# Deeper row ring with relocated output staging, and a reordered VectorE schedule in the token, mixing and expert phases

A Trainium2 kernel in raw Bass, reviewed for correctness before it was run.

## The reference

~~~python
import numpy as np
import jax
import jax.numpy as jnp
def _softmax(x, axis=-1):
    return jax.nn.softmax(x, axis=axis)
def _gelu(x):
    return jax.nn.gelu(x, approximate=True)
def _silu(x):
    return jax.nn.silu(x)
def _sigmoid(x):
    return jax.nn.sigmoid(x)
def _layernorm(x, axis=-1, eps=1e-05):
    m = jnp.mean(x, axis=axis, keepdims=True)
    v = jnp.var(x, axis=axis, keepdims=True)
    return (x - m) / jnp.sqrt(v + eps)
def _scatter_add(tgt, idx, src, axis=0):
    return tgt.at[idx].add(src)
def _segment_sum(src, seg, n):
    return jax.ops.segment_sum(src, seg, n)
kernel_name = 'mk_audio_tower_d1_tok_audfeat1024_r4_abd26c'
def setup_inputs(seed: int=0):
    np.random.seed(seed)
    _w = jnp.asarray
    def _rec_inputs():
        import jax
        import jax.numpy as jnp
        _rk = jax.random.key(seed)
        x = -0.000125008 + 0.999885 * jax.random.normal(jax.random.fold_in(_rk, 1), (16, 2048, 64), jnp.float32)
        return x
    x = _rec_inputs()
    def _L0_tok_setup():
        import jax, jax.numpy as jnp
        import numpy as np
        PATCH_LEN = 16
        STRIDE = 8
        D_MODEL = 256
        INPUT_DIM = 64
        B, L = (64, 2048)
        PATCH_DIM = INPUT_DIM * PATCH_LEN
        EPS = 1e-05
        def _patchify(x):
            n_patches = (L - PATCH_LEN) // STRIDE + 1
            starts = jnp.arange(n_patches) * STRIDE
            idx = starts[:, None] + jnp.arange(PATCH_LEN)
            patches = x[:, idx, :]
            patches = jnp.transpose(patches, (0, 1, 3, 2))
            return patches.reshape(x.shape[0], n_patches, PATCH_DIM)
        key = jax.random.key(seed)
        k1, k2, k3 = jax.random.split(key, 3)
        x = jax.random.normal(k1, (B, L, INPUT_DIM), dtype=jnp.float32)
        W = jax.random.normal(k2, (PATCH_DIM, D_MODEL), dtype=jnp.float32) / np.sqrt(PATCH_DIM)
        b = jnp.zeros((D_MODEL,), dtype=jnp.float32)
        gamma = jnp.ones((PATCH_DIM,), dtype=jnp.float32)
        beta = jnp.zeros((PATCH_DIM,), dtype=jnp.float32)
        return {'x': x, 'W': W, 'b': b, 'gamma': gamma, 'beta': beta}
    _L0_tok_all = _L0_tok_setup()
    _L0_tok_in = {k: v for k, v in _L0_tok_all.items() if k in ('W', 'b', 'gamma', 'beta')}
    del _L0_tok_all
    def _L0_attn_setup():
        import jax, jax.numpy as jnp
        import numpy as np
        import math
        B, S, D, H, DH = (4, 512, 256, 8, 64)
        SCALE = 1.0 / math.sqrt(DH)
        EPS = 1e-08
        def _xavier(key, shape, gain):
            std = gain * np.sqrt(2.0 / (shape[0] + shape[1]))
            return (jax.random.normal(key, shape, jnp.float32) * std).astype(jnp.float32)
        def _stable_lse(a, b):
            m = jnp.maximum(a, b)
            return m + jnp.log1p(jnp.exp(-jnp.abs(a - b)))
        key = jax.random.key(seed)
        ks = jax.random.split(key, 7)
        return {'x': jax.random.normal(ks[0], (B, S, D), jnp.float32), 'W_q': _xavier(ks[1], (H * DH, D), 0.1), 'W_k': _xavier(ks[2], (H * DH, D), 0.1), 'W_v': _xavier(ks[3], (D, D), 1.0), 'W_alpha_w': jax.random.normal(ks[4], (H * DH, D), jnp.float32) * 0.01, 'W_alpha_b': jnp.ones((H * DH,), jnp.float32), 'W_o': _xavier(ks[5], (D, D), 0.1)}
    _L0_attn_all = _L0_attn_setup()
    _L0_attn_in = {k: v for k, v in _L0_attn_all.items() if k in ('W_q', 'W_k', 'W_v', 'W_alpha_w', 'W_alpha_b', 'W_o')}
    del _L0_attn_all
    def _L0_ffn_setup():
        import jax, jax.numpy as jnp
        import numpy as np
        B, T, E, C, H, G = (2, 512, 8, 256, 512, 16)
        key = jax.random.key(seed)
        ks = jax.random.split(key, 7)
        return {'hidden_states': jax.random.normal(ks[0], (B, T, C), jnp.float32), 'w_red': jax.random.normal(ks[1], (C, G), jnp.float32) * 0.02, 'wg': jax.random.normal(ks[2], (E, G), jnp.float32), 'W1': jax.random.normal(ks[3], (E, C, H), jnp.float32) * 0.02, 'b1': jax.random.normal(ks[4], (E, H), jnp.float32) * 0.02, 'W2': jax.random.normal(ks[5], (E, H, C), jnp.float32) * 0.02, 'b2': jax.random.normal(ks[6], (E, C), jnp.float32) * 0.02}
    _L0_ffn_all = _L0_ffn_setup()
    _L0_ffn_in = {k: v for k, v in _L0_ffn_all.items() if k in ('w_red', 'wg', 'W1', 'b1', 'W2', 'b2')}
    del _L0_ffn_all
    return {'x': x, 'L0_tok_W': _L0_tok_in['W'], 'L0_tok_b': _L0_tok_in['b'], 'L0_tok_gamma': _L0_tok_in['gamma'], 'L0_tok_beta': _L0_tok_in['beta'], 'L0_attn_W_q': _L0_attn_in['W_q'], 'L0_attn_W_k': _L0_attn_in['W_k'], 'L0_attn_W_v': _L0_attn_in['W_v'], 'L0_attn_W_alpha_w': _L0_attn_in['W_alpha_w'], 'L0_attn_W_alpha_b': _L0_attn_in['W_alpha_b'], 'L0_attn_W_o': _L0_attn_in['W_o'], 'L0_ffn_w_red': _L0_ffn_in['w_red'], 'L0_ffn_wg': _L0_ffn_in['wg'], 'L0_ffn_W1': _L0_ffn_in['W1'], 'L0_ffn_b1': _L0_ffn_in['b1'], 'L0_ffn_W2': _L0_ffn_in['W2'], 'L0_ffn_b2': _L0_ffn_in['b2']}
def reference(x, L0_tok_W, L0_tok_b, L0_tok_gamma, L0_tok_beta, L0_attn_W_q, L0_attn_W_k, L0_attn_W_v, L0_attn_W_alpha_w, L0_attn_W_alpha_b, L0_attn_W_o, L0_ffn_w_red, L0_ffn_wg, L0_ffn_W1, L0_ffn_b1, L0_ffn_W2, L0_ffn_b2):
    import jax
    import jax.numpy as jnp
    def _L0_tok_ref(x, W, b, gamma, beta):
        import jax, jax.numpy as jnp
        import numpy as np
        PATCH_LEN = 16
        STRIDE = 8
        D_MODEL = 256
        INPUT_DIM = 64
        B, L = (64, 2048)
        PATCH_DIM = INPUT_DIM * PATCH_LEN
        EPS = 1e-05
        def _patchify(x):
            n_patches = (L - PATCH_LEN) // STRIDE + 1
            starts = jnp.arange(n_patches) * STRIDE
            idx = starts[:, None] + jnp.arange(PATCH_LEN)
            patches = x[:, idx, :]
            patches = jnp.transpose(patches, (0, 1, 3, 2))
            return patches.reshape(x.shape[0], n_patches, PATCH_DIM)
        p = _patchify(x)
        mu = jnp.mean(p, axis=-1, keepdims=True)
        var = jnp.mean(jnp.square(p - mu), axis=-1, keepdims=True)
        p_norm = (p - mu) * jax.lax.rsqrt(var + EPS) * gamma + beta
        return jnp.einsum('bnk,kd->bnd', p_norm, W) + b
    def _L0_attn_ref(x, W_q, W_k, W_v, W_alpha_w, W_alpha_b, W_o):
        import jax, jax.numpy as jnp
        import numpy as np
        import math
        B, S, D, H, DH = (4, 512, 256, 8, 64)
        SCALE = 1.0 / math.sqrt(DH)
        EPS = 1e-08
        def _xavier(key, shape, gain):
            std = gain * np.sqrt(2.0 / (shape[0] + shape[1]))
            return (jax.random.normal(key, shape, jnp.float32) * std).astype(jnp.float32)
        def _stable_lse(a, b):
            m = jnp.maximum(a, b)
            return m + jnp.log1p(jnp.exp(-jnp.abs(a - b)))
        Bx, Sx, _ = x.shape
        q = (x @ W_q.T).reshape(Bx, Sx, H, DH)
        k = (x @ W_k.T).reshape(Bx, Sx, H, DH)
        v = x @ W_v.T
        b = (q * k).sum(-1) * SCALE
        alpha = (x @ W_alpha_w.T + W_alpha_b).reshape(Bx, Sx, H, DH)
        a = -jax.nn.softplus(alpha).sum(-1)
        vs = jnp.sign(v)
        vs = jnp.where(vs == 0, jnp.ones_like(vs), vs)
        vl = jnp.log(jnp.abs(v) + EPS)
        ln0 = b[:, 0]
        nm0 = b[:, 0, :, None] + vl[:, 0, None, :]
        sg0 = jnp.broadcast_to(vs[:, 0, None, :], nm0.shape)
        y0 = (sg0 * jnp.exp(nm0 - ln0[..., None])).sum(-2)
        def step(carry, inp):
            ln, nm, sg = carry
            a_t, b_t, vl_t, vs_t = inp
            ln = _stable_lse(a_t + ln, b_t)
            dec = a_t[..., None] + nm
            new = b_t[..., None] + vl_t[:, None, :]
            m = jnp.maximum(dec, new)
            ssum = sg * jnp.exp(dec - m) + vs_t[:, None, :] * jnp.exp(new - m)
            nsg = jnp.sign(ssum)
            nsg = jnp.where(nsg == 0, jnp.ones_like(nsg), nsg)
            nm = m + jnp.log(jnp.abs(ssum) + EPS)
            y = (nsg * jnp.exp(nm - ln[..., None])).sum(-2)
            return ((ln, nm, nsg), y)
        xs = (jnp.moveaxis(a[:, 1:], 1, 0), jnp.moveaxis(b[:, 1:], 1, 0), jnp.moveaxis(vl[:, 1:], 1, 0), jnp.moveaxis(vs[:, 1:], 1, 0))
        _, ys = jax.lax.scan(step, (ln0, nm0, sg0), xs)
        y = jnp.concatenate([y0[:, None, :], jnp.moveaxis(ys, 0, 1)], axis=1)
        return y @ W_o.T
    def _L0_ffn_ref(hidden_states, w_red, wg, W1, b1, W2, b2):
        import jax, jax.numpy as jnp
        import numpy as np
        B, T, E, C, H, G = (2, 512, 8, 256, 512, 16)
        b, t, c = hidden_states.shape
        x = hidden_states.reshape(-1, c)
        x_red = x @ w_red
        wg_n = wg / jnp.maximum(jnp.linalg.norm(wg, axis=1, keepdims=True), 0.0001)
        logits = x_red @ wg_n.T
        gates = jax.nn.softmax(logits, axis=1)
        scores = jnp.max(gates, axis=1)
        idx = jnp.argmax(gates, axis=1)
        h = jnp.einsum('nc,ech->neh', x, W1) + b1[None]
        h = jnp.take_along_axis(h, idx[:, None, None], axis=1)[:, 0, :]
        h = jax.nn.gelu(h, approximate=False)
        o = jnp.einsum('nh,ehc->nec', h, W2) + b2[None]
        o = jnp.take_along_axis(o, idx[:, None, None], axis=1)[:, 0, :]
        o = o * scores[:, None]
        return o.reshape(b, t, c)
    h = _L0_tok_ref(x, L0_tok_W, L0_tok_b, L0_tok_gamma, L0_tok_beta)
    h = h + _L0_attn_ref(_layernorm(h, axis=-1), L0_attn_W_q, L0_attn_W_k, L0_attn_W_v, L0_attn_W_alpha_w, L0_attn_W_alpha_b, L0_attn_W_o)
    h = h + _L0_ffn_ref(_layernorm(h, axis=-1), L0_ffn_w_red, L0_ffn_wg, L0_ffn_W1, L0_ffn_b1, L0_ffn_W2, L0_ffn_b2)
    return h
_drawn_inputs = setup_inputs
def setup_inputs(seed=0):
    import zlib
    import numpy as np
    out = dict(_drawn_inputs(seed))
    spreads = {'L0_tok_b': (0.0, 0.1),
     'L0_tok_gamma': (1.0, 0.2),
     'L0_tok_beta': (0.0, 0.1),
     'L0_attn_W_alpha_b': (1.0, 0.6)}
    factors = {'L0_attn_W_q': 64.0,
     'L0_attn_W_k': 64.0,
     'L0_ffn_w_red': 5.156,
     'L0_ffn_wg': 5.201,
     'L0_ffn_W1': 5.155,
     'L0_ffn_b1': 8.0,
     'L0_ffn_W2': 5.01,
     'L0_ffn_b2': 8.0,
     'L0_attn_W_alpha_w': 4.801}
    for name, (base, spread) in spreads.items():
        noise = np.random.default_rng([zlib.crc32(name.encode()), seed]).standard_normal(out[name].shape)
        drawn = base * np.exp(spread * noise) if base else spread * noise
        out[name] = jnp.asarray(drawn.astype(out[name].dtype))
    for name, factor in factors.items():
        out[name] = (out[name] * factor).astype(out[name].dtype)
    return out
~~~

## The kernel before

This version passed the check below.

Parts that the change does not touch are left out, as marked.

~~~python
from contextlib import ExitStack
import numpy as np
import concourse.bass as bass
from concourse import mybir
F32 = mybir.dt.float32
F16 = mybir.dt.float16
I32 = mybir.dt.int32
U32 = mybir.dt.uint32
ALU = mybir.AluOpType
ACT = mybir.ActivationFunctionType
AX = mybir.AxisListType.X
P = 128
B, L, DIN = 16, 2048, 64
STRIDE, PATCH = 8, 16
GROUP = STRIDE * DIN
NG = L // STRIDE
NTOK = (L - PATCH) // STRIDE + 1
KG = GROUP // P
KC = 2 * KG
D = 256
DC = D // P
HEADS, DH = 8, 64
HD = HEADS * DH
E, FF = 8, 512
FC = FF // P
TILES = 2 * B
CH = 32
NCH = 2 * P // CH
CT = P // CH
ROWC = D + 4
SLOTS = (B * NTOK + E * (P - 1)) // P
RING = 4
ROUNDS, REST = divmod(SLOTS, RING)
LN_EPS = 1e-5
V_EPS = 1e-8
NEG = -1.0e30
OUT_OF_RANGE = 1 << 20
WS = 64.0
SPAN = CH + 1
class Steps:
    def __init__(self, engine, sem, per):
        self.engine, self.sem, self.per = engine, sem, per
    def begin(self, n):
        self.base, self.done = n * self.per, 0
    def step(self, instruction):
        instruction.then_inc(self.sem, 1)
        self.done += 1
    def settle(self, hold=lambda engine, value: value):
        self.engine.wait_ge(self.sem, hold(self.engine, self.base + self.done))
    def end(self):
        assert self.done == self.per, (self.done, self.per)
def build(nc, x, tok_W, tok_b, tok_gamma, tok_beta, W_q, W_k, W_v, W_aw, W_ab, W_o,
          w_red, wg, W1, b1, W2, b2, out):
    with ExitStack() as ctx:
        def sb(name, shape, dt=F32):
            return ctx.enter_context(nc.sbuf_tensor(name, shape, dt))
        def sem(name):
            return ctx.enter_context(nc.semaphore(name))
        routed = nc.dram_tensor("routed_rows", [SLOTS * P, ROWC], F32, kind="Internal").ap()
        routed_tiles = routed.rearrange("(i p) c -> i p c", p=P)
        out_rows = out.rearrange("b n d -> (b n) d")
        banks = ctx.enter_context(nc.psum_tensor("banks", [P, 8, 512], F32))
# ... lines 63 to 141 left out
        at = 0
        def over(cols):
            nonlocal at
            at += cols
            assert at <= TILES * D
            return flat[:, at - cols:at]
        lg = over(256).rearrange("p (t e) -> p t e", e=E)
        oh = over(256).rearrange("p (t e) -> p t e", e=E)
        t8 = over(256).rearrange("p (t e) -> p t e", e=E)
        tot = over(256).rearrange("p (t e) -> p t e", e=E)
        cum = over(256).rearrange("p (t e) -> p t e", e=E)
        zer = over(256)
        cmp8 = over(SLOTS * E).rearrange("p (i e) -> p i e", e=E)
        rt = over(32 * 4)
        mx, mw, sumexp, posf = (rt[:, 32 * i:32 * i + 32] for i in range(4))
        r8 = over(8 * 4)
        ntile, tend, tstart, _ = (r8[:, 8 * i:8 * i + 8] for i in range(4))
        slotf = over(SLOTS)
        posi = over(32).bitcast(I32)
        sloti = over(SLOTS).bitcast(I32)
        b2w = over(E * D).rearrange("p (e d) -> p e d", e=E)
        xr = over(RING * ROWC).rearrange("p (w c) -> p w c", w=RING)
        xnD = over(D)
        xh = over(D // 2).bitcast(F16).rearrange("p (c t) -> p c t", c=DC)
        xl = over(D // 2).bitcast(F16).rearrange("p (c t) -> p c t", c=DC)
        gel = over(FF).rearrange("p (f t) -> p f t", f=FC)
        gh = over(FF // 2).bitcast(F16).rearrange("p (f t) -> p f t", f=FC)
        gl = over(FF // 2).bitcast(F16).rearrange("p (f t) -> p f t", f=FC)
        yt = over(D)
        yo = over(RING * D).rearrange("p (w d) -> p w d", w=RING)
        valid = sb("valid", [P, TILES])
        pad_pos = sb("pad_pos", [P, TILES])
        rank_w = sb("rank_w", [P, E])
        thr = sb("thr", [P, 32])
        slot_no = sb("slot_no", [P, SLOTS])
        ii = sb("ii", [P, 64], I32)
        oid = sb("oid", [P, RING], I32)
        wred_sb = sb("wred_sb", [P, DC, 16])
        wg_sb = sb("wg_sb", [E, 16])
        wg_sq = sb("wg_sq", [E, 16])
        wg_norm = sb("wg_norm", [E, 2])
        router_T = sb("router_T", [16, D + E])
        tokc = sb("tokc", [P, D])
        tok_b_wide = sb("tok_b_wide", [P, D])
        raw = flat[:, 0:16 * D].rearrange("p (o c) -> p o c", c=D)
        names = """consts consts2 const_steps const_steps_p init_out wload wraw_ready misc_in tok_w_in wsplit_hi wsplit_lo
            beta_wide_ready bias_ready gamma_done colsum_ready tokprep
            router_norm router_root router_steps router_prep router_t router_weights router_mm router_done
            x_in xt_ready xt_evac gst_done gst_steps tok_done h_done ln_steps var_ready rstd_ready xn_ready
            xnt_ready xhi_done xlo_done q_ready k_ready al_ready q_copied qk_done al_copied act_steps
            ln_done sp_steps sp_done vt_ready u_steps u_done vh_done vl_done vo_ready vo_copied
            w_in w_hi w_lo
            ba_ready gate_steps gate_exp gate_args lam_done lam_b lam_q lb_zero
            lb_ready lb_used es_steps es_ready l_ready l_copied out_ready h2_done h2_steps var2_ready rstd2_ready
            xn2_ready t2_ready t2_evac lg_done qb_ready q_done
            r_steps r_args r_exp oh_ready counts route_ready b2_in scattered
            row_in_0 row_in_1 row_in_2 row_in_3 xd_ready xdt_ready xdh_done xdl_done m1_ready gelu_done g_steps g_done
            m2_ready yt_done y_steps y_done y_out_0 y_out_1 y_out_2 y_out_3""".split()
        s = {n: sem(n) for n in names}
        def bank(i, n=512):
            return banks[:, i, 0:n]
        def apart(engine, value):
            if not isinstance(value, int):
                value = engine.snap(engine.to_reg(value))
            engine.wait_ge(s["consts"], 1)
            return value
        block = ctx.enter_context(nc.Block())
        @block.sync
        def _(sp_):
            for m, w in enumerate((W_q, W_k, W_aw)):
                sp_.dma_start(raw[:, 4 * m:4 * m + 4, :], w.rearrange("(o p) c -> p o c", p=P)).then_inc(s["wraw_ready"], 16)
            sp_.dma_start(raw[:, 12:14, :], W_v.rearrange("(o p) c -> p o c", p=P)).then_inc(s["wraw_ready"], 16)
            sp_.dma_start(raw[:, 14:16, :], W_o.rearrange("(o p) c -> p o c", p=P)).then_inc(s["wraw_ready"], 16)
            def load_x(b):
                if not (isinstance(b, int) and b == 0):
                    sp_.wait_ge(s["xt_ready"], 2 * b)
                    sp_.wait_ge(s["gst_done"], b)
                sp_.dma_start(xg, x[b].rearrange("(j g r) c -> g j (r c)", j=2, r=STRIDE)).then_inc(s["x_in"], 16)
            def load_expert_part(n):
# ... lines 221 to 251 left out
            for c in range(NCH):
                sp_.dma_start(lamB[c:c + 1, :, :, 1:SPAN], late["lam"][:, CH * c:CH * c + CH]).then_inc(s["lam_b"], 16)
            sp_.wait_ge(s["lg_done"], TILES)
            sp_.dma_start(b2w, b2.partition_broadcast(P)).then_inc(s["b2_in"], 16)
            sp_.wait_ge(s["scattered"], 16 * TILES)
            def load_rows(i, w, first=False):
                if not first:
                    sp_.wait_ge(s["y_done"], i - RING + 1)
                sp_.dma_start(xr[:, w, :], routed_tiles[i]).then_inc(s[f"row_in_{w}"], 16)
            for w in range(RING):
# ... lines 262 to 268 left out
        def _(pe):
# ... lines 270 to 293 left out
            for c in range(DC):
                tr(banks[0:16, 2, c * P:c * P + P], wred_sb[:, c, :], ident[:])
            tr(banks[0:16, 2, D:D + E], wg_sb[:, :], ident[0:E, 0:E]).then_inc(s["router_t"], 1)
            pe.wait_ge(s["router_weights"], 1)
            for c in range(DC):
                mm(banks[:, 3, c * E:c * E + E], router_T[:, c * P:c * P + P], router_T[:, D:D + E], start=True, stop=True)
            tr(banks[:, 3, 64:64 + E * FC], b1_sb[:], ident[0:E * FC, 0:E * FC]).then_inc(s["router_mm"], 1)
            def transpose_x(b, j):
                if j == 0:
# ... lines 303 to 363 left out
            def project_out(b):
# ... lines 365 to 370 left out
                last.then_inc(s["vo_ready"], 1)
            def step(b, first=False, ahead=2):
                if ahead >= 1:
                    tokenise(b + 1, 0)
# ... lines 375 to 406 left out
            def spread_chunk(p, k):
                t = 4 * p + k
                if not (isinstance(p, int) and t < 2):
                    pe.wait_ge(s["lb_used"], apart(pe, t - 1))
                mm(banks[:, k % 2, 0:HEADS * SPAN], sel_chunk[:, k % 2, :],
                   lamB[:, 2 * p + k // 2].rearrange("p h s -> p (h s)"), start=True, stop=True).then_inc(s["lb_ready"], 1)
            def spread_heads(p):
                if not (isinstance(p, int) and p == 0):
                    pe.wait_ge(s["q_done"], apart(pe, p))
                mm(bank(5, 2 * P), sel_head[:], lamQ[:, p, :], start=True, stop=True).then_inc(s["qb_ready"], 1)
            def chunk_ends(p):
                pe.wait_ge(s["es_ready"], 4 * p + 4)
                if not (isinstance(p, int) and p == 0):
                    pe.wait_ge(s["l_copied"], p)
                for k in range(4):
                    last = mm(bank(4, D), ends[:, k, :], vo[:, 4 * p + k, :], start=(k == 0), stop=(k == 3))
                last.then_inc(s["l_ready"], 1)
            def mix(p, k):
                t = 4 * p + k
# ... lines 426 to 432 left out
                mm(bank(2 + k % 2, D), qst[64 * b2_:64 * b2_ + 64, j * P:j * P + P], lst[64 * b2_:64 * b2_ + 64, :],
                   start=False, stop=True).then_inc(s["out_ready"], 1)
            def transpose_xn2(t, w):
                pe.wait_ge(s["xn2_ready"], t + 1)
                if not (isinstance(t, int) and t == 0):
                    pe.wait_ge(s["t2_evac"], t)
# ... lines 439 to 441 left out
            def logits(t, w):
# ... lines 443 to 446 left out
                last.then_inc(s["lg_done"], 1)
            def pair(p, ahead=True):
                chunk_ends(p)
                for k in range(4):
# ... lines 451 to 482 left out
            def transpose_rows(i):
                pe.wait_ge(s["xd_ready"], i + 1)
                if not (isinstance(i, int) and i == 0):
                    pe.wait_ge(s["xdl_done"], i)
                for c in range(DC):
                    last = tr(bank(2)[:, c * P:c * P + P], xnD[:, c * P:c * P + P], ident[:])
                last.then_inc(s["xdt_ready"], 1)
            def up(i):
                e = pe.value_load(sloti[0:1, bass.ds(i, 1)], min_val=0, max_val=E - 1)
                pe.wait_ge(s["xdl_done"], i + 1)
                for f in range(FC):
                    if f % 2 == 0 and not (isinstance(i, int) and i == 0):
                        pe.wait_ge(s["gelu_done"], FC * i - 2 + f)
                    n = 0
                    for c in range(DC):
# ... lines 498 to 502 left out
                    if f % 2:
                        last.then_inc(s["m1_ready"], 1)
                return e
            def down(i):
                e = pe.value_load(sloti[0:1, bass.ds(i, 1)], min_val=0, max_val=E - 1)
                pe.wait_ge(s["g_done"], i + 1)
                if not (isinstance(i, int) and i == 0):
                    pe.wait_ge(s["yt_done"], i)
                n = 0
                for f in range(FC):
                    for a, r_ in ((gh, w2h), (gh, w2l), (gl, w2h)):
                        last = mm(bank(3, D), a[:, f, :], r_[:, bass.ds(e * FC + f, 1), :].rearrange("p a b -> p (a b)"),
                                  start=(n == 0), stop=(n == 3 * FC - 1))
                        n += 1
                last.then_inc(s["m2_ready"], 1)
            pe.wait_ge(s["route_ready"], 1)
            transpose_rows(0)
# ... lines 520 to 532 left out
        def _(act):
# ... lines 534 to 583 left out
            def split_expert(n):
                act.wait_ge(s["w_in"], 32 * n + 32)
                af(w1h[:, n, :], stage1[:], ACT.Copy).then_inc(s["w_hi"], 1)
                af(w2h[:, bass.ds(2 * n, 2), :].rearrange("p q d -> p (q d)"), stage2[:], ACT.Copy).then_inc(s["w_hi"], 1)
            def step(b, first=False, ahead=2):
                if not first:
                    split_v(b - 1)
# ... lines 591 to 619 left out
            for r in range(8):
                act.dma_start(lamQ[:, r, :], late["lam"][16 * r:16 * r + 16, :]).then_inc(s["lam_q"], 16)
            def keep_ends(p):
                act.wait_ge(s["l_ready"], p + 1)
                af(lst[:], bank(4, D), ACT.Copy).then_inc(s["l_copied"], 1)
            def keep_xT2(t, w):
# ... lines 626 to 640 left out
            def split_rows(i):
                act.wait_ge(s["xdt_ready"], i + 1)
                if not (isinstance(i, int) and i == 0):
                    act.wait_ge(s["m1_ready"], 2 * i)
                af(xh.rearrange("p c t -> p (c t)"), bank(2, D), ACT.Copy).then_inc(s["xdh_done"], 1)
            split_rows(0)
            def slot(i, last=False):
                e = act.value_load(sloti[0:1, bass.ds(i, 1)], min_val=0, max_val=E - 1)
                if not (isinstance(i, int) and i == 0):
                    act.wait_ge(s["g_done"], i)
                for f in range(FC):
                    if f == FC - 1 and not last:
                        split_rows(i + 1)
                    if f % 2 == 0:
                        act.wait_ge(s["m1_ready"], 2 * i + 1 + f // 2)
                    af(gel[:, f, :], banks[:, f // 2, (f % 2) * P:(f % 2) * P + P], ACT.Gelu,
                       bias=b1t[:, bass.ds(e, 1), f:f + 1].rearrange("p a b -> p (a b)")).then_inc(s["gelu_done"], 1)
            slot(0)
            with act.Fori(1, SLOTS - 1) as i:
# ... lines 660 to 662 left out
        def _(dve):
            tt, ts, stt = nc.vector.tensor_tensor, nc.vector.tensor_scalar, nc.vector.scalar_tensor_tensor
            copy, reduce, scan = nc.vector.tensor_copy, nc.vector.tensor_reduce, nc.vector.tensor_tensor_scan
            def wide(ap, shape):
                return ap.unsqueeze(2).to_broadcast(shape)
            def repeated(ap, shape):
                return ap.unsqueeze(1).to_broadcast(shape)
            def weights_lo(n, dst):
                dve.wait_ge(s["wsplit_hi"], n + 1)
                hi, lo = dst
                stt(lo, bank(n), WS, hi, ALU.mult, ALU.subtract).then_inc(s["wsplit_lo"], 1)
            dve.wait_ge(s["consts"], 1)
            dve.wait_ge(s["tok_w_in"], 96)
# ... lines 676 to 681 left out
            prep.settle()
            copy(beta_wide, wide(bet[:], [P, KC, P])).then_inc(s["beta_wide_ready"], 1)
            dve.wait_ge(s["misc_in"], 16 * 5)
            prep.step(tt(wg_sq[:], wg_sb[:], wg_sb[:], ALU.mult))
            prep.settle()
            reduce(wg_norm[:, 0:1], wg_sq[:], AX, ALU.add).then_inc(s["router_norm"], 1)
            for n in range(8):
                m, c = n // 2, n % 2
# ... lines 690 to 698 left out
            prep.settle()
            ts(wg_sb[:], wg_sb[:], wg_norm[:, 0:1], None, ALU.mult).then_inc(s["router_prep"], 1)
            dve.wait_ge(s["bias_ready"], 1)
            tt(wtok, wtok, wide(gam[:], [P, KC, D]), ALU.mult).then_inc(s["gamma_done"], 1)
            dve.wait_ge(s["router_t"], 1)
            copy(router_T[:], banks[0:16, 2, 0:D + E]).then_inc(s["router_weights"], 1)
            tt(tok_bias[:], bank(0, D), tok_b_wide[:], ALU.add).then_inc(s["const_steps"], 1)
            nc.vector.memset(gT[:, :, 2 * P:2 * P + 1], 0.0).then_inc(s["const_steps"], 1)
            dve.wait_ge(s["router_mm"], 1)
            copy(b1t[:].rearrange("p e f -> p (e f)"), banks[:, 3, 64:64 + E * FC]).then_inc(s["const_steps"], 1)
            copy(wrg[:].rearrange("p c e -> p (c e)"), banks[:, 3, 0:DC * E]).then_inc(s["router_done"], 1)
            dve.wait_ge(s["colsum_ready"], 1)
            copy(colsum[:], bank(1, D)).then_inc(s["tokprep"], 1)
            prep.step(nc.vector.memset(ends[:], 0.0))
            prep.end()
# ... lines 714 to 717 left out
            def group_stats(b):
# ... lines 719 to 725 left out
                gsteps.step(nc.vector.bn_aggr(gst[:, 0, :], gst6[:, 0, :]))
                nc.vector.bn_aggr(gst[:, 1, :], gst6[:, 1, :]).then_inc(s["gst_done"], 1)
                gsteps.end()
            def normalise(b, j):
# ... lines 730 to 737 left out
                lsteps.settle()
                stt(sm[:, 4:5], sm[:, 3:4], sm[:, 3:4], sm[:, 2:3], ALU.mult, ALU.add).then_inc(s["var_ready"], 1)
                dve.wait_ge(s["rstd_ready"], 2 * t + 1)
                lsteps.step(stt(sm[:, 6:7], sm[:, 0:1], -0.5, sm[:, 5:6], ALU.mult, ALU.mult))
# ... lines 742 to 744 left out
                h = rows[:, bass.ds(t, 1), 0:D].rearrange("p a b -> p (a b)")
                stt(h, bank(2 + j, D), sm[:, 5:6], tokc[:], ALU.mult, ALU.add).then_inc(s["h_done"], 1)
                dve.wait_ge(s["h_done"], apart(dve, t + 1))
                lsteps.step(nc.vector.bn_stats(lst6[:], h))
# ... lines 749 to 751 left out
                lsteps.end()
                ts(sm[:, 7:8], sm[:, 10:11], LN_EPS, None, ALU.add).then_inc(s["var_ready"], 1)
                dve.wait_ge(s["rstd_ready"], 2 * t + 2)
                if not (isinstance(b, int) and b == 0):
                    dve.wait_ge(s["xnt_ready"], b)
                ts(xn[:, j, :], h, sm[:, 9:10], sm[:, 8:9], ALU.subtract, ALU.mult).then_inc(s["xn_ready"], 1)
            def split_xn(b):
                dve.wait_ge(s["xhi_done"], b + 1)
                if not (isinstance(b, int) and b == 0):
                    dve.wait_ge(s["vt_ready"], b)
                tt(xnT_l[:].rearrange("p c t -> p (c t)"), bank(1), xnT_h[:].rearrange("p c t -> p (c t)"),
                   ALU.subtract).then_inc(s["xlo_done"], 1)
            def gate_b(b, j):
                t = 2 * b + j
                dve.wait_ge(s["k_ready"], t + 1)
                dve.wait_ge(s["q_copied"], t + 1)
                stt(qk, bank(5), DH ** -0.5 / (WS * WS), q_sb, ALU.mult, ALU.mult).then_inc(s["qk_done"], 1)
                dve.wait_ge(s["qk_done"], t + 1)
                reduce(bsum[:, j, bass.ds(b * HEADS, HEADS)], qk.rearrange("p (h d) -> p h d", h=HEADS), AX, ALU.add)
            def alpha(b, j, first=False):
                t = 2 * b + j
                dve.wait_ge(s["al_ready"], t + 1)
                if not (first and j == 0):
                    dve.wait_ge(s["sp_done"], t)
                stt(al, bank(6), 1.0 / WS, alpha_bias[:], ALU.mult, ALU.add).then_inc(s["al_copied"], 1)
            def gate_a(b, j):
                t = 2 * b + j
# ... lines 779 to 787 left out
            def guard_v(b):
                usteps.begin(b)
                dve.wait_ge(s["vt_ready"], b + 1)
                if not (isinstance(b, int) and b == 0):
                    dve.wait_ge(s["vh_done"], b)
                usteps.step(ts(flat_u, bank(7), 0.0, 2 * V_EPS, ALU.is_ge, ALU.mult))
                usteps.settle()
                usteps.end()
                stt(flat_u, bank(7), 1.0 / WS, flat_u, ALU.mult, ALU.add).then_inc(s["u_done"], 1)
            def split_v(b):
                dve.wait_ge(s["vh_done"], b + 1)
                dve.wait_ge(s["u_done"], b + 1)
                if not (isinstance(b, int) and b == 0):
                    dve.wait_ge(s["vo_ready"], b)
                stt(vT_l[:].rearrange("p c t -> p (c t)"), flat_u, V_EPS, vT_h[:].rearrange("p c t -> p (c t)"),
                    ALU.subtract, ALU.subtract).then_inc(s["vl_done"], 1)
            def step(b, first=False, ahead=2):
                if not first:
                    split_v(b - 1)
                if ahead >= 1:
                    normalise(b + 1, 0)
                    normalise(b + 1, 1)
                if ahead >= 2:
                    group_stats(b + 2)
                alpha(b, 0, first)
                gate_b(b, 0)
                gate_a(b, 0)
                alpha(b, 1)
                gate_b(b, 1)
                guard_v(b)
                gate_a(b, 1)
                if ahead >= 1:
                    split_xn(b + 1)
            group_stats(0)
            normalise(0, 0)
            normalise(0, 1)
            group_stats(1)
            split_xn(0)
            step(0, first=True)
            with dve.Fori(1, B - 2) as b:
                step(b)
            step(B - 2, ahead=1)
            step(B - 1, ahead=0)
            split_v(B - 1)
            T = 2 * P
            gate = Steps(dve, s["gate_steps"], 9)
            gate.begin(0)
            dve.wait_ge(s["ba_ready"], 1)
            dve.wait_ge(s["tok_done"], TILES)
            dve.wait_ge(s["al_ready"], TILES)
            gate.step(copy(late["bT"], bank(0, T)))
            gate.step(ts(late["aT"], bank(1, T), -1.0, None, ALU.mult))
            gate.step(nc.vector.memset(late["m"][:, 0:1], NEG))
            gate.step(nc.vector.memset(late["r"][:, 0:1], 0.0))
            nc.vector.memset(lamB[:, :, :, 0:1], 0.0).then_inc(s["lb_zero"], 1)
            gate.settle()
            gate.step(scan(late["m"][:, 1:T + 1], late["aT"], late["bT"], NEG, ALU.add, ALU.max))
            gate.settle()
            gate.step(tt(late["ea"], late["aT"], late["m"][:, 0:T], ALU.add))
            gate.settle()
            tt(late["ea"], late["ea"], late["m"][:, 1:T + 1], ALU.subtract).then_inc(s["gate_args"], 1)
            tt(late["eb"], late["bT"], late["m"][:, 1:T + 1], ALU.subtract).then_inc(s["gate_args"], 1)
            dve.wait_ge(s["gate_exp"], 2)
            gate.step(scan(late["r"][:, 1:T + 1], late["ea"], late["eb"], 0.0, ALU.mult, ALU.add))
            gate.settle()
            gate.step(nc.vector.reciprocal(late["bT"], late["r"][:, 1:T + 1]))
            gate.step(tt(late["ea"], late["ea"], late["r"][:, 0:T], ALU.mult))
            gate.settle()
            gate.end()
            tt(late["lam"], late["ea"], late["bT"], ALU.mult).then_inc(s["lam_done"], 1)
            esteps = Steps(dve, s["es_steps"], 2)
            hsteps = Steps(dve, s["h2_steps"], 3)
            def chunk_decays(p, k):
                t = 4 * p + k
                first = isinstance(p, int) and p == 0
                esteps.begin(t)
                dve.wait_ge(s["lb_ready"], t + 1)
                scan(resp[:, 0:HEADS, :].rearrange("p h s -> p (h s)"), decay_in[:].rearrange("p h s -> p (h s)"),
                     banks[:, k % 2, 0:HEADS * SPAN], 0.0, ALU.add, ALU.mult).then_inc(s["lb_used"], 1)
                dve.wait_ge(s["lb_used"], t + 1)
                esteps.step(reduce(wsum[:], resp[:, :, 1:SPAN].rearrange("p h s -> p s h"), AX, ALU.add))
                if not first:
                    dve.wait_ge(s["l_ready"], p)
                col = 64 * (k // 2) + CH * (k % 2)
                end = resp[:, 0:HEADS, CH:SPAN].rearrange("p h s -> p (h s)")
                esteps.step(stt(ends[:, k, col:col + CH].rearrange("p (c h) -> p c h", c=CT),
                                repeated(end, [P, CT, HEADS]), last_row[:], mask4[:], ALU.add, ALU.mult))
                esteps.settle()
                esteps.end()
                if not first:
                    dve.wait_ge(s["out_ready"], t - 3)
                tt(wbd[:, k, :].rearrange("p (c s) -> p c s", c=CT), repeated(wsum[:], [P, CT, CH]), chunk_mask[:],
                   ALU.mult).then_inc(s["es_ready"], 1)
            def head_decays(p):
                dve.wait_ge(s["qb_ready"], p + 1)
                if not (isinstance(p, int) and p == 0):
                    dve.wait_ge(s["out_ready"], 4 * p)
                scan(qst[:], head_state_in[:], bank(5, T), 0.0, ALU.add, ALU.mult).then_inc(s["q_done"], 1)
            def residual(p, k):
                t = 4 * p + k
                hsteps.begin(t)
                row = rows[:, bass.ds(t, 1), :].rearrange("p a b -> p (a b)")
                dve.wait_ge(s["out_ready"], t + 1)
                tt(row[:, 0:D], bank(2 + k % 2, D), row[:, 0:D], ALU.add).then_inc(s["h2_done"], 1)
                dve.wait_ge(s["h2_done"], apart(dve, t + 1))
                hsteps.step(nc.vector.bn_stats(lst6[:], row[:, 0:D]))
                hsteps.settle(apart)
                mean, rstd = (sm[:, 2 * (k % 2) + n:2 * (k % 2) + n + 1] for n in range(2))
                hsteps.step(nc.vector.bn_aggr(sm[:, 2 * (k % 2):2 * (k % 2) + 2], lst6[:]))
                hsteps.settle()
                hsteps.step(ts(rstd, rstd, LN_EPS, None, ALU.add))
                hsteps.end()
                dve.wait_ge(s["rstd2_ready"], t + 1)
                if not (isinstance(p, int) and t < 2):
                    dve.wait_ge(s["t2_ready"], t - 1)
                ts(xn2[:, k % 2, :], row[:, 0:D], mean, rstd, ALU.subtract, ALU.mult).then_inc(s["xn2_ready"], 1)
                copy(row[:, D + 1:D + 3], sm[:, 2 * (k % 2):2 * (k % 2) + 2])
            def pair(p, ahead=True):
                for k in range(4):
                    if ahead:
                        chunk_decays(p + 1, k)
                    residual(p, k)
                if ahead:
                    head_decays(p + 1)
            dve.wait_ge(s["router_steps"], 8)
            dve.wait_ge(s["consts2"], 1)
            head_decays(0)
            for k in range(4):
                chunk_decays(0, k)
            pair(0)
            with dve.Fori(1, 7) as p:
                pair(p)
            pair(7, ahead=False)
            T8 = [P, TILES, E]
            r = Steps(dve, s["r_steps"], 32)
            r.begin(0)
            dve.wait_ge(s["lg_done"], TILES)
            r.step(copy(lg.rearrange("p t e -> p (t e)"), bank(7, TILES * E)))
            r.step(nc.vector.memset(zer, 0.0))
            r.settle()
            r.step(reduce(mx, lg, AX, ALU.max))
            r.settle()
            tt(t8, lg, wide(mx, T8), ALU.subtract).then_inc(s["r_args"], 1)
            r.step(tt(oh, lg, wide(mx, T8), ALU.is_ge))
            r.settle()
            r.step(tt(oh, oh, repeated(rank_w[:], T8), ALU.mult))
            r.settle()
            r.step(reduce(mw, oh, AX, ALU.max))
            r.settle()
            r.step(tt(oh, repeated(rank_w[:], T8), wide(mw, T8), ALU.is_equal))
            r.settle()
            tt(oh, oh, wide(valid[:], T8), ALU.mult).then_inc(s["oh_ready"], 1)
            dve.wait_ge(s["r_exp"], 1)
            r.step(reduce(sumexp, t8, AX, ALU.add))
# ... lines 942 to 977 left out
            r.end()
            copy(sloti, slotf).then_inc(s["route_ready"], 1)
            dve.wait_ge(s["route_ready"], 1)
            dve.wait_ge(s["b2_in"], 16)
            gsplit = Steps(dve, s["g_steps"], 1)
            ysteps = Steps(dve, s["y_steps"], 1)
            def norm_rows(i, w, g):
                dve.wait_ge(s[f"row_in_{w}"], 16 * g + 16)
                if not (isinstance(i, int) and i == 0):
                    dve.wait_ge(s["xdt_ready"], i)
                ts(xnD, xr[:, w, 0:D], xr[:, w, D + 1:D + 2], xr[:, w, D + 2:D + 3], ALU.subtract,
                   ALU.mult).then_inc(s["xd_ready"], 1)
            def split_rows(i):
                dve.wait_ge(s["xdh_done"], i + 1)
                if not (isinstance(i, int) and i == 0):
                    dve.wait_ge(s["m1_ready"], 2 * i)
                tt(xl.rearrange("p c t -> p (c t)"), bank(2, D), xh.rearrange("p c t -> p (c t)"),
                   ALU.subtract).then_inc(s["xdl_done"], 1)
            def split_gelu(i):
                gsplit.begin(i)
                dve.wait_ge(s["gelu_done"], FC * (i + 1))
                if not (isinstance(i, int) and i == 0):
                    dve.wait_ge(s["m2_ready"], i)
                gsplit.step(copy(gh.rearrange("p f t -> p (f t)"), gel.rearrange("p f t -> p (f t)")))
                gsplit.settle()
                gsplit.end()
                tt(gl.rearrange("p f t -> p (f t)"), gel.rearrange("p f t -> p (f t)"),
                   gh.rearrange("p f t -> p (f t)"), ALU.subtract).then_inc(s["g_done"], 1)
            def finish(i, w, g):
                e = dve.value_load(sloti[0:1, bass.ds(i, 1)], min_val=0, max_val=E - 1)
                ysteps.begin(i)
                dve.wait_ge(s["m2_ready"], i + 1)
                tt(yt, bank(3, D), b2w[:, bass.ds(e, 1), :].rearrange("p a b -> p (a b)"), ALU.add).then_inc(s["yt_done"], 1)
                dve.wait_ge(s["yt_done"], i + 1)
                if not (isinstance(i, int) and i < RING):
                    dve.wait_ge(s[f"y_out_{w}"], 16 * g)
                ysteps.step(stt(yo[:, w, :], yt, xr[:, w, D:D + 1], xr[:, w, 0:D], ALU.mult, ALU.add))
                ysteps.end()
                copy(oid[:, w:w + 1], xr[:, w, D + 3:D + 4].bitcast(I32)).then_inc(s["y_done"], 1)
            def slots(g, count=RING, first=False, last=False):
                for w in range(count):
                    i = RING * g + w
                    if not (first and w == 0):
                        finish(i - 1, (w - 1) % RING, g - 1 if w == 0 else g)
                    if not (last and w == count - 1):
                        split_rows(i + 1)
                    if not (last and w >= count - 2):
                        norm_rows(i + 2, (w + 2) % RING, g if w + 2 < RING else g + 1)
                    split_gelu(i)
            norm_rows(0, 0, 0)
            split_rows(0)
            norm_rows(1, 1, 0)
            slots(0, first=True)
            with dve.Fori(1, ROUNDS) as g:
                slots(g)
            slots(ROUNDS, REST, last=True)
            finish(SLOTS - 1, REST - 1, ROUNDS)
        @block.gpsimd
        def _(pool):
            g = nc.gpsimd
            ptt = g.tensor_tensor
            made = Steps(pool, s["const_steps_p"], 1000)
            made.begin(0)
            def clear(ap, value=0.0):
                made.step(g.memset(ap, value))
            def select(ap, pattern, base, cm, op, fill):
                made.settle()
                made.step(g.affine_select(out=ap, in_=ap, pattern=pattern, compare_op=op, fill=fill, base=base,
                                          channel_multiplier=cm))
            NE, GE = ALU.not_equal, ALU.is_ge
            for ap in (ident, shift, corner):
# ... lines 1049 to 1097 left out
            def roots(b, j):
                t = 2 * b + j
                for n, (src, dst) in enumerate(((4, 5), (7, 8))):
                    pool.wait_ge(s["var_ready"], 2 * t + n + 1)
                    ptt(sm[:, dst:dst + 1], sm[:, src:src + 1], minus_half[:], ALU.pow).then_inc(s["rstd_ready"], 1)
            def expert_lo(n):
                pool.wait_ge(s["w_hi"], apart(pool, 2 * n + 1))
                ptt(w1l[:, n, :], stage1[:], w1h[:, n, :], ALU.subtract).then_inc(s["w_lo"], 1)
                pool.wait_ge(s["w_hi"], apart(pool, 2 * n + 2))
                two = lambda w: w[:, bass.ds(2 * n, 2), :].rearrange("p q d -> p (q d)")
                ptt(two(w2l), stage2[:], two(w2h), ALU.subtract).then_inc(s["w_lo"], 1)
            roots(0, 0)
            roots(0, 1)
# ... lines 1111 to 1115 left out
            def root2(t, w):
                pool.wait_ge(s["h2_steps"], 3 * t + 3)
                ptt(sm[:, 2 * w + 1:2 * w + 2], sm[:, 2 * w + 1:2 * w + 2], minus_half[:], ALU.pow).then_inc(s["rstd2_ready"], 1)
            with pool.Fori(0, TILES // 2) as h:
                root2(2 * h, 0)
# ... lines 1121 to 1127 left out
            def store(i, w):
                pool.wait_ge(s["y_done"], apart(pool, i + 1))
                pool.indirect_dma_start(out_rows, bass.IndirectOffsetOnAxis(ap=oid[:, w:w + 1].bitcast(U32), axis=0),
                                        yo[:, w, :], None, bounds_check=B * NTOK - 1,
# ... lines 1132 to 1139 left out
def kernel(x, L0_tok_W, L0_tok_b, L0_tok_gamma, L0_tok_beta, L0_attn_W_q, L0_attn_W_k, L0_attn_W_v,
# ... lines 1141 to 1150 left out
    for name, value in given.items():
        a = np.ascontiguousarray(value)
        arrays["in_" + name] = a
        args.append(nc.dram_tensor("in_" + name, a.shape, mybir.dt.from_np(a.dtype), kind="ExternalInput").ap())
    args.append(nc.dram_tensor("out", (B, NTOK, D), F32, kind="ExternalOutput").ap())
# ... lines 1156 to 1158 left out
~~~

## The change

The expert phase gets six row and output buffers instead of four, with six load and six store semaphores. The overlaid scratch cannot hold the larger ring, so the output staging moves onto the `proj` storage. VectorE work is also reordered to hide waits. The alpha copy runs ahead of the group statistics, the four parts of a chunk's decay work are interleaved with the residual and statistics chain of the current tile, and an expert slot's final combine is issued after the next slot's gelu split.

~~~diff
--- before.py
+++ after.py
@@ -28,9 +28,9 @@
 NCH = 2 * P // CH
 CT = P // CH
 ROWC = D + 4
 SLOTS = (B * NTOK + E * (P - 1)) // P
-RING = 4
+RING = 6
 ROUNDS, REST = divmod(SLOTS, RING)
 LN_EPS = 1e-5
 V_EPS = 1e-8
 NEG = -1.0e30
@@ -167,9 +167,9 @@
         gel = over(FF).rearrange("p (f t) -> p f t", f=FC)
         gh = over(FF // 2).bitcast(F16).rearrange("p (f t) -> p f t", f=FC)
         gl = over(FF // 2).bitcast(F16).rearrange("p (f t) -> p f t", f=FC)
         yt = over(D)
-        yo = over(RING * D).rearrange("p (w d) -> p w d", w=RING)
+        yo = proj[:, 0:RING * D].rearrange("p (w d) -> p w d", w=RING)
         valid = sb("valid", [P, TILES])
         pad_pos = sb("pad_pos", [P, TILES])
         rank_w = sb("rank_w", [P, E])
         thr = sb("thr", [P, 32])
@@ -194,10 +194,10 @@
             ba_ready gate_steps gate_exp gate_args lam_done lam_b lam_q lb_zero
             lb_ready lb_used es_steps es_ready l_ready l_copied out_ready h2_done h2_steps var2_ready rstd2_ready
             xn2_ready t2_ready t2_evac lg_done qb_ready q_done
             r_steps r_args r_exp oh_ready counts route_ready b2_in scattered
-            row_in_0 row_in_1 row_in_2 row_in_3 xd_ready xdt_ready xdh_done xdl_done m1_ready gelu_done g_steps g_done
-            m2_ready yt_done y_steps y_done y_out_0 y_out_1 y_out_2 y_out_3""".split()
+            row_in_0 row_in_1 row_in_2 row_in_3 row_in_4 row_in_5 xd_ready xdt_ready xdh_done xdl_done m1_ready gelu_done g_steps g_done
+            m2_ready yt_done y_steps y_done y_out_0 y_out_1 y_out_2 y_out_3 y_out_4 y_out_5""".split()
         s = {n: sem(n) for n in names}
         def bank(i, n=512):
             return banks[:, i, 0:n]
         def apart(engine, value):
@@ -806,11 +806,11 @@
                     split_v(b - 1)
                 if ahead >= 1:
                     normalise(b + 1, 0)
                     normalise(b + 1, 1)
+                alpha(b, 0, first)
                 if ahead >= 2:
                     group_stats(b + 2)
-                alpha(b, 0, first)
                 gate_b(b, 0)
                 gate_a(b, 0)
                 alpha(b, 1)
                 gate_b(b, 1)
@@ -856,65 +856,88 @@
             gate.end()
             tt(late["lam"], late["ea"], late["bT"], ALU.mult).then_inc(s["lam_done"], 1)
             esteps = Steps(dve, s["es_steps"], 2)
             hsteps = Steps(dve, s["h2_steps"], 3)
-            def chunk_decays(p, k):
-                t = 4 * p + k
-                first = isinstance(p, int) and p == 0
-                esteps.begin(t)
-                dve.wait_ge(s["lb_ready"], t + 1)
-                scan(resp[:, 0:HEADS, :].rearrange("p h s -> p (h s)"), decay_in[:].rearrange("p h s -> p (h s)"),
-                     banks[:, k % 2, 0:HEADS * SPAN], 0.0, ALU.add, ALU.mult).then_inc(s["lb_used"], 1)
-                dve.wait_ge(s["lb_used"], t + 1)
-                esteps.step(reduce(wsum[:], resp[:, :, 1:SPAN].rearrange("p h s -> p s h"), AX, ALU.add))
-                if not first:
-                    dve.wait_ge(s["l_ready"], p)
-                col = 64 * (k // 2) + CH * (k % 2)
-                end = resp[:, 0:HEADS, CH:SPAN].rearrange("p h s -> p (h s)")
-                esteps.step(stt(ends[:, k, col:col + CH].rearrange("p (c h) -> p c h", c=CT),
-                                repeated(end, [P, CT, HEADS]), last_row[:], mask4[:], ALU.add, ALU.mult))
-                esteps.settle()
-                esteps.end()
-                if not first:
-                    dve.wait_ge(s["out_ready"], t - 3)
-                tt(wbd[:, k, :].rearrange("p (c s) -> p c s", c=CT), repeated(wsum[:], [P, CT, CH]), chunk_mask[:],
-                   ALU.mult).then_inc(s["es_ready"], 1)
+            class Chunk:
+                def __init__(self, p, k):
+                    self.p, self.k, self.t = p, k, 4 * p + k
+                    self.first = isinstance(p, int) and p == 0
+                def scan(self):
+                    esteps.begin(self.t)
+                    dve.wait_ge(s["lb_ready"], self.t + 1)
+                    scan(resp[:, 0:HEADS, :].rearrange("p h s -> p (h s)"), decay_in[:].rearrange("p h s -> p (h s)"),
+                         banks[:, self.k % 2, 0:HEADS * SPAN], 0.0, ALU.add, ALU.mult).then_inc(s["lb_used"], 1)
+                def sum_heads(self):
+                    dve.wait_ge(s["lb_used"], self.t + 1)
+                    esteps.step(reduce(wsum[:], resp[:, :, 1:SPAN].rearrange("p h s -> p s h"), AX, ALU.add))
+                def keep_ends(self):
+                    k = self.k
+                    if not self.first:
+                        dve.wait_ge(s["l_ready"], self.p)
+                    col = 64 * (k // 2) + CH * (k % 2)
+                    end = resp[:, 0:HEADS, CH:SPAN].rearrange("p h s -> p (h s)")
+                    esteps.step(stt(ends[:, k, col:col + CH].rearrange("p (c h) -> p c h", c=CT),
+                                    repeated(end, [P, CT, HEADS]), last_row[:], mask4[:], ALU.add, ALU.mult))
+                def spread(self):
+                    esteps.settle()
+                    esteps.end()
+                    if not self.first:
+                        dve.wait_ge(s["out_ready"], self.t - 3)
+                    tt(wbd[:, self.k, :].rearrange("p (c s) -> p c s", c=CT), repeated(wsum[:], [P, CT, CH]),
+                       chunk_mask[:], ALU.mult).then_inc(s["es_ready"], 1)
             def head_decays(p):
                 dve.wait_ge(s["qb_ready"], p + 1)
                 if not (isinstance(p, int) and p == 0):
                     dve.wait_ge(s["out_ready"], 4 * p)
                 scan(qst[:], head_state_in[:], bank(5, T), 0.0, ALU.add, ALU.mult).then_inc(s["q_done"], 1)
-            def residual(p, k):
+            def slot(p, k, ahead):
                 t = 4 * p + k
+                chunk = Chunk(p + 1, k)
                 hsteps.begin(t)
                 row = rows[:, bass.ds(t, 1), :].rearrange("p a b -> p (a b)")
+                stats = sm[:, 2 * (k % 2):2 * (k % 2) + 2]
+                mean, rstd = stats[:, 0:1], stats[:, 1:2]
+                if ahead:
+                    chunk.scan()
                 dve.wait_ge(s["out_ready"], t + 1)
                 tt(row[:, 0:D], bank(2 + k % 2, D), row[:, 0:D], ALU.add).then_inc(s["h2_done"], 1)
+                if ahead:
+                    chunk.sum_heads()
                 dve.wait_ge(s["h2_done"], apart(dve, t + 1))
                 hsteps.step(nc.vector.bn_stats(lst6[:], row[:, 0:D]))
+                if ahead:
+                    chunk.keep_ends()
                 hsteps.settle(apart)
-                mean, rstd = (sm[:, 2 * (k % 2) + n:2 * (k % 2) + n + 1] for n in range(2))
-                hsteps.step(nc.vector.bn_aggr(sm[:, 2 * (k % 2):2 * (k % 2) + 2], lst6[:]))
+                hsteps.step(nc.vector.bn_aggr(stats, lst6[:]))
+                if ahead:
+                    chunk.spread()
                 hsteps.settle()
                 hsteps.step(ts(rstd, rstd, LN_EPS, None, ALU.add))
                 hsteps.end()
+            def normalise2(t, k):
+                row = rows[:, bass.ds(t, 1), :].rearrange("p a b -> p (a b)")
+                stats = sm[:, 2 * (k % 2):2 * (k % 2) + 2]
                 dve.wait_ge(s["rstd2_ready"], t + 1)
-                if not (isinstance(p, int) and t < 2):
+                if not (isinstance(t, int) and t < 2):
                     dve.wait_ge(s["t2_ready"], t - 1)
-                ts(xn2[:, k % 2, :], row[:, 0:D], mean, rstd, ALU.subtract, ALU.mult).then_inc(s["xn2_ready"], 1)
-                copy(row[:, D + 1:D + 3], sm[:, 2 * (k % 2):2 * (k % 2) + 2])
+                ts(xn2[:, k % 2, :], row[:, 0:D], stats[:, 0:1], stats[:, 1:2], ALU.subtract,
+                   ALU.mult).then_inc(s["xn2_ready"], 1)
+                copy(row[:, D + 1:D + 3], stats)
             def pair(p, ahead=True):
                 for k in range(4):
-                    if ahead:
-                        chunk_decays(p + 1, k)
-                    residual(p, k)
+                    slot(p, k, ahead)
+                    normalise2(4 * p + k, k)
                 if ahead:
                     head_decays(p + 1)
             dve.wait_ge(s["router_steps"], 8)
             dve.wait_ge(s["consts2"], 1)
             head_decays(0)
             for k in range(4):
-                chunk_decays(0, k)
+                chunk = Chunk(0, k)
+                chunk.scan()
+                chunk.sum_heads()
+                chunk.keep_ends()
+                chunk.spread()
             pair(0)
             with dve.Fori(1, 7) as p:
                 pair(p)
             pair(7, ahead=False)
@@ -1016,15 +1039,15 @@
                 copy(oid[:, w:w + 1], xr[:, w, D + 3:D + 4].bitcast(I32)).then_inc(s["y_done"], 1)
             def slots(g, count=RING, first=False, last=False):
                 for w in range(count):
                     i = RING * g + w
-                    if not (first and w == 0):
-                        finish(i - 1, (w - 1) % RING, g - 1 if w == 0 else g)
                     if not (last and w == count - 1):
                         split_rows(i + 1)
                     if not (last and w >= count - 2):
                         norm_rows(i + 2, (w + 2) % RING, g if w + 2 < RING else g + 1)
                     split_gelu(i)
+                    if not (first and w == 0):
+                        finish(i - 1, (w - 1) % RING, g - 1 if w == 0 else g)
             norm_rows(0, 0, 0)
             split_rows(0)
             norm_rows(1, 1, 0)
             slots(0, first=True)
~~~

## The check

The check is the build for the chip, then a run in the instruction-level simulator with its race detector on. The run must end, and the outputs must be finite and agree with the reference within bounds. The ways it can end:

A. it passes
B. a data race: two accesses to the same memory (SBUF, PSUM or DRAM) that nothing orders, a PSUM bank conflict among them
C. a semaphore race: a wait that different increments can meet, or an increment or clear that is not ordered with a wait and can change what the wait sees
D. deadlock or hang: instructions wait on each other for ever, whether the build finds the cycle, the simulator stops, or the run times out
E. NaN or inf turns up in an output or on the way
F. wrong values: finite, but they differ from the reference by more than the check allows
G. a read of memory that was never written or still holds another tile's data, or an access out of bounds
H. the build refuses the kernel: no space, an operand or instruction that the hardware rules do not allow, or a check of the builder such as low-precision accumulation
I. the chip stops the program with an error

## The review, before the run

**Ring arithmetic.** SLOTS = (4080 + 1016) // 128 = 39, so ROUNDS, REST go from 9, 3 to 6, 3. The last round covers slots 36 to 38. `row_in_2` must reach 16·6+16 = 112, and slots 2, 8, …, 38 give seven loads. `finish(35, 5, 5)` waits for `y_out_5` ≥ 80, and slots 5, 11, 17, 23, 29 give five stores. The wrap `g if w + 2 < RING else g + 1` holds at w = 4 and 5. The names list comes to about 115 semaphores, below the 256 on the core, of which some are reserved.

**Space.** The overlay before `xr` ends at column 4166. `xr` takes 1560, and the buffers through `yt` end at 7518, under 8192. Keeping `yo` there would have reached 9054. `yo` needs 1536 columns of `proj`, whose declaration is not shown. The earlier contents of those `proj` columns should be dead after the gates, and VectorE has since waited on `lg_done`, `scattered` rows and much else.

**Row reuse.** `load_rows(i)` waits for `y_done` ≥ i−5. `norm_rows(i+2)` therefore needs only `finish(i-4)`, which was issued three iterations earlier. `oid` grows with RING.

**`finish` after `split_gelu`: deadlock.** `split_gelu(i)` needs `m2_ready` ≥ i, which is `down(i-1)`. That needs `g_done` ≥ i and `yt_done` ≥ i−1, both from the previous VectorE iteration. `down(i)` needs `yt_done` ≥ i from `finish(i-1)`, now later in the same iteration, but it also needs `split_gelu(i)`. There is no cycle. Bank 3 is still guarded by `yt_done`, and bank 2 by `xdh_done` and `xdl_done`.

**`yt` reuse.** Inside the rounds, the settle in `split_gelu(i+1)` stands between the read of `yt` in `finish(i-1)` and the write in `finish(i)`. At the tail, `finish(37)` is followed directly by `finish(38)`. `m2_ready` 39 depends on `split_gelu(38)` and `yt_done` 38, neither of which covers the `stt` that reads `yt`. Only VectorE program order separates that read from the next write, with `copy(oid…)` between. Write-after-write is covered by the `yt_done` wait. A read followed by a later write on one in-order engine should be safe; the documented same-engine danger is a read after a write.

**Interleaved slot.**
- `scan` to `reduce` is covered by `lb_used`, row add to `bn_stats` by `h2_done`, and `bn_stats` to `bn_aggr` to `ts` by the two settles.
- `wsum` and `ends` to `wbd` are covered by `esteps.settle()` at 2t'+2.
- Counts per chunk stay 2 and per tile stay 3, so both `end()` asserts hold.
- The `wbd` wait is `out_ready` ≥ t'−3 = t+1, the same value the row add already met.
- `l_ready` ≥ p+1 comes from `chunk_ends(p)`, before any mix of that pair.
- The next `reduce` into `wsum` follows the `rstd2_ready` wait, which implies `ts(rstd…)` and everything before it has finished.
- `lst6` and `sm` reuse is settled as before.
- Inside `Chunk.scan`, the bare name `scan` resolves to the enclosing function's variable, because class scope is not visible to methods.
- With `ahead=False` the object is built but emits nothing.

**Alpha before `group_stats(b+2)`.** It needs `al_ready` for tile 2b and `sp_done` for tile 2b−1. The x load for b+2 is gated by `group_stats(b+1)`, which ran in the previous step. Statistics for b+2 gate only the load of b+3 and later tokenising. A cycle would require SP to queue expert weights needed now behind that load, which is unlikely but lies in hidden lines.

**Build.** The VectorE expert loop grows from four to six `value_load`s and wait expressions per trip. The pair loop already carries dozens of register expressions.

**Numerics and initialisation.** The arithmetic is unchanged, and each `yo` slice is fully written before its store.

Least trusted: the tail pair `finish(37)`, `finish(38)` sharing `yt`, then the unseen extent of `proj`.

Chances: A 71%, B 12%, C 2%, D 5%, E 1%, F 2%, G 2%, H 4%, I 1%.

Forecast: A.

## The result

The version failed with a data race.

~~~text
RaceCondition: Single-core race (core 0)
WRITE(vo) without proper synchronization with prior op READ(vo) which is DVE instruction #1311, but this WRITE is only synchronized with DVE instructions through #1310.
Prior Instruction I-3840 : DVE TensorScalarPtr wait:S[y_out_1]>=96 out=[dt.float32@proj_set+256:[[3072, 128], [1, 256]]] in=[dt.float32@vo_set+7262:[[8192, 128], [1, 256]], dt.float32@vo_set+4682:[[8192, 128], [1, 1]], dt.float32@vo_set+4426:[[8192, 128], [1, 256]]] op0=AluOpType.mult reverse0=False op1=AluOpType.add reverse1=False apply_transpose=False is_tensor_scalar_addr=False is_scalar_tensor_tensor=True is_tensor_tensor_scan=False negate_second_output=False  update:S[y_steps]++1
Current Instruction I-3852 : DVE TensorTensor out=[dt.float32@vo_set+7262:[[8192, 128], [1, 256]]] in=[dt.float32@banks_set+1536:[[4096, 128], [1, 256]], dt.float32@vo_set:R[DVE_tmp_3859][[8192, 128], [1, 256]]] op=AluOpType.add  update:S[yt_done]++1
~~~

## The repair

A later version passed the same check. Against the failing version:

~~~diff
--- before.py
+++ after.py
@@ -1024,18 +1024,20 @@
                 gsplit.step(copy(gh.rearrange("p f t -> p (f t)"), gel.rearrange("p f t -> p (f t)")))
                 gsplit.settle()
                 gsplit.end()
                 tt(gl.rearrange("p f t -> p (f t)"), gel.rearrange("p f t -> p (f t)"),
                    gh.rearrange("p f t -> p (f t)"), ALU.subtract).then_inc(s["g_done"], 1)
             def finish(i, w, g):
                 e = dve.value_load(sloti[0:1, bass.ds(i, 1)], min_val=0, max_val=E - 1)
                 ysteps.begin(i)
                 dve.wait_ge(s["m2_ready"], i + 1)
+                if not (isinstance(i, int) and i == 0):
+                    dve.wait_ge(s["y_steps"], i)
                 tt(yt, bank(3, D), b2w[:, bass.ds(e, 1), :].rearrange("p a b -> p (a b)"), ALU.add).then_inc(s["yt_done"], 1)
                 dve.wait_ge(s["yt_done"], i + 1)
                 if not (isinstance(i, int) and i < RING):
                     dve.wait_ge(s[f"y_out_{w}"], 16 * g)
                 ysteps.step(stt(yo[:, w, :], yt, xr[:, w, D:D + 1], xr[:, w, 0:D], ALU.mult, ALU.add))
                 ysteps.end()
                 copy(oid[:, w:w + 1], xr[:, w, D + 3:D + 4].bitcast(I32)).then_inc(s["y_done"], 1)
             def slots(g, count=RING, first=False, last=False):
                 for w in range(count):
~~~

## Why

**The fault.** Two neighbouring `finish` calls share the one buffer `yt`. After the change, no wait between the last two calls of the expert phase covers the first one's read of `yt`.

`finish(i)` writes `yt` with `tt(yt, bank(3, D), …)` and reads it with `ysteps.step(stt(yo[:, w, :], yt, …))`. The next `finish` must not write `yt` until that read is known to be done.

**Which pair.** The prior instruction waits for `S[y_out_1]>=96`. The code waits for `16 * g` on `y_out_{w}`, so w = 1 and g = 6, which is slot 6·6 + 1 = 37. Its inputs agree: `vo_set+7262` is `yt`, and 4426 is `xr` at w = 1 (4166 + 260). The write that follows is `finish(SLOTS - 1, REST - 1, ROUNDS)`, that is `finish(38, 2, 6)`.

**Order before the change.** VectorE ran `finish(37)`, then `split_gelu(38)`, then `finish(38)`. The `gsplit.settle()` inside `split_gelu(38)` waited on a VectorE instruction later than the `stt`. The tool counts what is known as VectorE instructions "through" a number, so that wait covered the read. `m2_ready` ≥ 39 covered it as well, through `g_done` 39.

**Order after the change.** VectorE runs `split_gelu(38)`, then `finish(37)`, then `finish(38)`. Before its write, `finish(38)` waits only for `m2_ready` ≥ 39.
- That comes from `down(38)`, which needs `g_done` ≥ 39. The increment is issued before `finish(37)`.
- It also needs `yt_done` ≥ 38, which is the `tt` of `finish(37)`, issued just before the `stt`.

So the known progress ends one instruction short of the read. This fits "DVE instruction #1311" against "only synchronized with DVE instructions through #1310". The `copy(oid…)` between the two adds no wait.

In earlier slots the moved `finish` is still safe. `split_gelu(i+1)` with its settle lies between `finish(i-1)` and `finish(i)`. Only the last pair has no split between its two calls.

**The repair.** The added `dve.wait_ge(s["y_steps"], i)` stands before the write to `yt`. The `stt` of each `finish` raises `y_steps` by one, so a value of i means the reads of slots 0 to i−1 are done. For `finish(38)` it waits for 38, the `stt` of `finish(37)`. This is a true completion wait on the conflicting read, so it cures the ordering and does not merely quiet the checker. The guard for i = 0 skips a wait that would be trivial. In the other slots the settle had already given the order, so the wait adds no ordering there.

**What had no part.** The repair leaves `RING = 6`, `yo` on `proj`, the early `alpha` and the interleaved `Chunk` work as they were, and that version passed. With a ring of four, REST is also 3 and the tail has the same shape, so the moved `finish` alone should race there too (not run). A wait at the tail call only should also suffice (not run).

**Not settled.** No run shows the values the failing version would have produced.

## On a chip

Nothing shown settles harm on a chip. The Trainium skill's page "VectorE: DVE Perf Modes" measures stale data for a same-engine read after a write. Here a write follows a read on an in-order queue with a small copy between, so the later write would probably land after the read, but no page or run shown confirms that order.

## The review in hindsight

The review found the exact pair. It worked out that `m2_ready` 39 depends on `split_gelu(38)` and `yt_done` 38, "neither of which covers the `stt` that reads `yt`", and named the tail pair as least trusted. It then closed the point with "A read followed by a later write on one in-order engine should be safe; the documented same-engine danger is a read after a write." It gave B 12% and chose A.

That sentence put a guess about the hardware in place of the check's own question, which is whether anything that the race detector counts orders the two accesses. Elsewhere the review held to the stricter standard: the reuse of `wsum` and of `yt` within the rounds was each cleared by naming a wait or settle.

The code gave the answer before any run. The earlier version had `split_gelu(38)` between the two calls, so its settle and the `m2_ready` wait covered the read; after the move no wait between the calls does. `y_steps` is raised by the `stt` of every `finish`, and none of its waits appears in the code shown.

Its other doubt, the extent of `proj`, is answered by the tool's row step of 3072 elements against the 1536 that `yo` needs.

## What to carry to other kernels

When work is moved later in a software-pipelined loop, list which waits used to fall between two uses of each single-copy buffer, and check the peeled last trips separately from the steady loop. A wait inside a neighbouring stage may be the only ordering, and it vanishes where that stage no longer runs between the two uses. Here the race detector did not accept VectorE program order alone as ordering a read before a later write, so look for a wait that covers the read.
